# Gated slot attention stage: query projection, first tap and convolution moved one unit further ahead, with a double-buffered query tile

A Trainium2 kernel in raw Bass, reviewed for correctness before it was run.

## The reference

~~~python
import numpy as np
import jax
import jax.numpy as jnp
def _softmax(x, axis=-1):
    return jax.nn.softmax(x, axis=axis)
def _gelu(x):
    return jax.nn.gelu(x, approximate=True)
def _silu(x):
    return jax.nn.silu(x)
def _sigmoid(x):
    return jax.nn.sigmoid(x)
def _layernorm(x, axis=-1, eps=1e-05):
    m = jnp.mean(x, axis=axis, keepdims=True)
    v = jnp.var(x, axis=axis, keepdims=True)
    return (x - m) / jnp.sqrt(v + eps)
def _scatter_add(tgt, idx, src, axis=0):
    return tgt.at[idx].add(src)
def _segment_sum(src, seg, n):
    return jax.ops.segment_sum(src, seg, n)
kernel_name = 'mk_decoder_preln_d1_seqx_r8_06e241'
def setup_inputs(seed: int=0):
    np.random.seed(seed)
    _w = jnp.asarray
    def _rec_inputs():
        import jax
        import jax.numpy as jnp
        _rk = jax.random.key(seed)
        x = -0.0003929 + 0.9999 * jax.random.normal(jax.random.fold_in(_rk, 1), (32, 64, 256), jnp.float32)
        _lenS = 64 - jax.random.randint(jax.random.fold_in(_rk, 7), (32,), 0, max(1, 64 // 4) + 1, jnp.int32)
        _lenS2 = 64 - jax.random.randint(jax.random.fold_in(_rk, 8), (32,), 0, max(1, 64 // 4) + 1, jnp.int32)
        _ctx_1024P = jax.random.normal(jax.random.fold_in(_rk, 11), (32, 16, 128), jnp.float32)
        _ctx_1024c = jax.random.dirichlet(jax.random.fold_in(_rk, 511), 0.3 * jnp.ones((16,), jnp.float32), (32, 64))
        _ctx_1024t = jnp.einsum('bsk,bkd->bsd', _ctx_1024c, _ctx_1024P)
        _ctx_1024t = _ctx_1024t * jax.lax.rsqrt(jnp.mean(jnp.square(_ctx_1024t)) + 1e-12) * 0.953939
        ctx_1024 = 0.000227908 + 0.99994 * (_ctx_1024t + 0.3 * jax.random.normal(jax.random.fold_in(_rk, 611), (32, 64, 128), jnp.float32))
        return (x, ctx_1024)
    x, ctx_1024 = _rec_inputs()
    def _L0_attn_setup():
        import jax, jax.numpy as jnp
        import numpy as np
        B, T, HID = (1, 128, 256)
        H, DK, DV, M, KW = (16, 128, 128, 128, 4)
        SCALE = DK ** (-0.5)
        EPS = 1e-05
        def short_conv(x, w):
            K = w.shape[1]
            xp = jnp.pad(x, ((0, 0), (K - 1, 0), (0, 0)))
            t = x.shape[1]
            y = sum((xp[:, i:i + t] * w[:, i] for i in range(K)))
            return jax.nn.silu(y)
        def l2norm(x):
            return x * jax.lax.rsqrt(jnp.sum(x * x, axis=-1, keepdims=True) + 1e-06)
        def gsa2_scan(q, k, v, w, g, beta):
            b = q.shape[0]
            tm = lambda x: jnp.moveaxis(x, 1, 0)
            Sk0 = jnp.zeros((b, H, DK, M), q.dtype)
            Sv0 = jnp.zeros((b, H, M, DV), q.dtype)
            def step(carry, xs):
                Sk, Sv = carry
                q_t, k_t, v_t, w_t, g_t, b_t = xs
                gt = jnp.exp(g_t)
                bw = b_t[:, :, None] * w_t
                Sk = Sk * gt[:, :, None, :] + k_t[..., :, None] * bw[:, :, None, :]
                Sv = Sv * gt[..., None] + bw[..., None] * v_t[:, :, None, :]
                s = jnp.einsum('bhd,bhdm->bhm', q_t, Sk) * SCALE
                a = jax.nn.softmax(s, axis=-1)
                o_t = jnp.einsum('bhm,bhmd->bhd', a, Sv)
                return ((Sk, Sv), o_t)
            (_, _), o = jax.lax.scan(step, (Sk0, Sv0), (tm(q), tm(k), tm(v), tm(w), tm(g), tm(beta)))
            return jnp.moveaxis(o, 0, 1)
        key = jax.random.key(seed)
        ks = jax.random.split(key, 16)
        s = 0.02
        return {'hidden_states': jax.random.normal(ks[0], (B, T, HID), jnp.float32), 'Wq': jax.random.normal(ks[1], (HID, H * DK), jnp.float32) * s, 'Wk': jax.random.normal(ks[2], (HID, H * DK), jnp.float32) * s, 'Wv': jax.random.normal(ks[3], (HID, H * DV), jnp.float32) * s, 'Ww': jax.random.normal(ks[4], (HID, H * M), jnp.float32) * s, 'cq': jax.random.normal(ks[5], (H * DK, KW), jnp.float32) * 0.2, 'ck': jax.random.normal(ks[6], (H * DK, KW), jnp.float32) * 0.2, 'cv': jax.random.normal(ks[7], (H * DV, KW), jnp.float32) * 0.2, 'Wf1': jax.random.normal(ks[8], (HID, DV), jnp.float32) * s, 'Wf2': jax.random.normal(ks[9], (DV, H * M), jnp.float32) * s, 'Wb': jax.random.normal(ks[10], (HID, H), jnp.float32) * s, 'Wg1': jax.random.normal(ks[11], (HID, DV), jnp.float32) * s, 'Wg2': jax.random.normal(ks[12], (DV, H * DV), jnp.float32) * s, 'bg2': jnp.zeros((H * DV,), jnp.float32), 'norm_w': jnp.ones((DV,), jnp.float32), 'Wo': jax.random.normal(ks[13], (H * DV, HID), jnp.float32) * s}
    _L0_attn_all = _L0_attn_setup()
    _L0_attn_in = {k: v for k, v in _L0_attn_all.items() if k in ('Wq', 'Wk', 'Wv', 'Ww', 'cq', 'ck', 'cv', 'Wf1', 'Wf2', 'Wb', 'Wg1', 'Wg2', 'bg2', 'norm_w', 'Wo')}
    del _L0_attn_all
    def _L0_xattn_setup():
        import jax, jax.numpy as jnp
        import numpy as np
        EPS = 1e-05
        def rmsnorm(x, g, eps=EPS):
            var = jnp.mean(jnp.square(x), axis=-1, keepdims=True)
            return x * jax.lax.rsqrt(var + eps) * g
        key = jax.random.key(seed)
        ks = jax.random.split(key, 8)
        B, Sq, Skv = (2, 512, 64)
        dim, cdim, H, D = (256, 128, 16, 128)
        inner = H * D
        s = lambda f: 1.0 / np.sqrt(f)
        return {'hidden_states': jax.random.normal(ks[0], (B, Sq, dim), jnp.float32), 'encoder_hidden_states': jax.random.normal(ks[1], (B, Skv, cdim), jnp.float32), 'Wq': jax.random.normal(ks[2], (dim, inner), jnp.float32) * s(dim), 'Wk': jax.random.normal(ks[3], (cdim, inner), jnp.float32) * s(cdim), 'Wv': jax.random.normal(ks[4], (cdim, inner), jnp.float32) * s(cdim), 'Wo': jax.random.normal(ks[5], (inner, dim), jnp.float32) * s(inner), 'gq': jnp.ones((D,), jnp.float32), 'gk': jnp.ones((D,), jnp.float32)}
    _L0_xattn_all = _L0_xattn_setup()
    _L0_xattn_in = {k: v for k, v in _L0_xattn_all.items() if k in ('Wq', 'Wk', 'Wv', 'Wo', 'gq', 'gk')}
    del _L0_xattn_all
    def _L0_ffn_setup():
        import jax, jax.numpy as jnp
        import numpy as np
        B, S, D, E, TOPK = (4, 256, 256, 8, 2)
        key = jax.random.key(seed)
        k1, k2, k3 = jax.random.split(key, 3)
        x = jax.random.normal(k1, (B, S, D), dtype=jnp.float32)
        gate_w = jax.random.normal(k2, (E, D), dtype=jnp.float32) * 0.02
        expert_w = jax.random.normal(k3, (E, D, D), dtype=jnp.float32) / np.sqrt(D)
        expert_b = jnp.zeros((E, D), dtype=jnp.float32)
        return {'x': x, 'gate_w': gate_w, 'expert_w': expert_w, 'expert_b': expert_b}
    _L0_ffn_all = _L0_ffn_setup()
    _L0_ffn_in = {k: v for k, v in _L0_ffn_all.items() if k in ('gate_w', 'expert_w', 'expert_b')}
    del _L0_ffn_all
    return {'x': x, 'ctx_1024': ctx_1024, 'L0_attn_Wq': _L0_attn_in['Wq'], 'L0_attn_Wk': _L0_attn_in['Wk'], 'L0_attn_Wv': _L0_attn_in['Wv'], 'L0_attn_Ww': _L0_attn_in['Ww'], 'L0_attn_cq': _L0_attn_in['cq'], 'L0_attn_ck': _L0_attn_in['ck'], 'L0_attn_cv': _L0_attn_in['cv'], 'L0_attn_Wf1': _L0_attn_in['Wf1'], 'L0_attn_Wf2': _L0_attn_in['Wf2'], 'L0_attn_Wb': _L0_attn_in['Wb'], 'L0_attn_Wg1': _L0_attn_in['Wg1'], 'L0_attn_Wg2': _L0_attn_in['Wg2'], 'L0_attn_bg2': _L0_attn_in['bg2'], 'L0_attn_norm_w': _L0_attn_in['norm_w'], 'L0_attn_Wo': _L0_attn_in['Wo'], 'L0_xattn_Wq': _L0_xattn_in['Wq'], 'L0_xattn_Wk': _L0_xattn_in['Wk'], 'L0_xattn_Wv': _L0_xattn_in['Wv'], 'L0_xattn_Wo': _L0_xattn_in['Wo'], 'L0_xattn_gq': _L0_xattn_in['gq'], 'L0_xattn_gk': _L0_xattn_in['gk'], 'L0_ffn_gate_w': _L0_ffn_in['gate_w'], 'L0_ffn_expert_w': _L0_ffn_in['expert_w'], 'L0_ffn_expert_b': _L0_ffn_in['expert_b']}
def reference(x, ctx_1024, L0_attn_Wq, L0_attn_Wk, L0_attn_Wv, L0_attn_Ww, L0_attn_cq, L0_attn_ck, L0_attn_cv, L0_attn_Wf1, L0_attn_Wf2, L0_attn_Wb, L0_attn_Wg1, L0_attn_Wg2, L0_attn_bg2, L0_attn_norm_w, L0_attn_Wo, L0_xattn_Wq, L0_xattn_Wk, L0_xattn_Wv, L0_xattn_Wo, L0_xattn_gq, L0_xattn_gk, L0_ffn_gate_w, L0_ffn_expert_w, L0_ffn_expert_b):
    import jax
    import jax.numpy as jnp
    def _L0_attn_ref(hidden_states, Wq, Wk, Wv, Ww, cq, ck, cv, Wf1, Wf2, Wb, Wg1, Wg2, bg2, norm_w, Wo):
        import jax, jax.numpy as jnp
        import numpy as np
        B, T, HID = (1, 128, 256)
        H, DK, DV, M, KW = (16, 128, 128, 128, 4)
        SCALE = DK ** (-0.5)
        EPS = 1e-05
        def short_conv(x, w):
            K = w.shape[1]
            xp = jnp.pad(x, ((0, 0), (K - 1, 0), (0, 0)))
            t = x.shape[1]
            y = sum((xp[:, i:i + t] * w[:, i] for i in range(K)))
            return jax.nn.silu(y)
        def l2norm(x):
            return x * jax.lax.rsqrt(jnp.sum(x * x, axis=-1, keepdims=True) + 1e-06)
        def gsa2_scan(q, k, v, w, g, beta):
            b = q.shape[0]
            tm = lambda x: jnp.moveaxis(x, 1, 0)
            Sk0 = jnp.zeros((b, H, DK, M), q.dtype)
            Sv0 = jnp.zeros((b, H, M, DV), q.dtype)
            def step(carry, xs):
                Sk, Sv = carry
                q_t, k_t, v_t, w_t, g_t, b_t = xs
                gt = jnp.exp(g_t)
                bw = b_t[:, :, None] * w_t
                Sk = Sk * gt[:, :, None, :] + k_t[..., :, None] * bw[:, :, None, :]
                Sv = Sv * gt[..., None] + bw[..., None] * v_t[:, :, None, :]
                s = jnp.einsum('bhd,bhdm->bhm', q_t, Sk) * SCALE
                a = jax.nn.softmax(s, axis=-1)
                o_t = jnp.einsum('bhm,bhmd->bhd', a, Sv)
                return ((Sk, Sv), o_t)
            (_, _), o = jax.lax.scan(step, (Sk0, Sv0), (tm(q), tm(k), tm(v), tm(w), tm(g), tm(beta)))
            return jnp.moveaxis(o, 0, 1)
        h = hidden_states
        q = short_conv(h @ Wq, cq)
        k = short_conv(h @ Wk, ck)
        v = short_conv(h @ Wv, cv)
        w = short_conv(h @ Ww, cv)
        g = jax.nn.log_sigmoid(h @ Wf1 @ Wf2)
        beta = jax.nn.sigmoid(h @ Wb)
        rs = lambda x, d: x.reshape(x.shape[0], x.shape[1], -1, d)
        q, k = (rs(q, DK), rs(k, DK))
        v = rs(v, DV)
        w = l2norm(rs(w, M))
        g = rs(g, M)
        o = gsa2_scan(q, k, v, w, g, beta)
        gate = rs(h @ Wg1 @ Wg2 + bg2, DV)
        o = o * jax.lax.rsqrt(jnp.mean(o * o, axis=-1, keepdims=True) + EPS)
        o = o * norm_w * jax.nn.sigmoid(gate)
        o = o.reshape(o.shape[0], o.shape[1], -1)
        return o @ Wo
    def _L0_xattn_ref(hidden_states, encoder_hidden_states, Wq, Wk, Wv, Wo, gq, gk):
        import jax, jax.numpy as jnp
        import numpy as np
        EPS = 1e-05
        def rmsnorm(x, g, eps=EPS):
            var = jnp.mean(jnp.square(x), axis=-1, keepdims=True)
            return x * jax.lax.rsqrt(var + eps) * g
        B, Sq, _ = hidden_states.shape
        Skv = encoder_hidden_states.shape[1]
        D = gq.shape[0]
        H = Wq.shape[1] // D
        scale = 1.0 / np.sqrt(D)
        q = (hidden_states @ Wq).reshape(B, Sq, H, D)
        k = (encoder_hidden_states @ Wk).reshape(B, Skv, H, D)
        v = (encoder_hidden_states @ Wv).reshape(B, Skv, H, D)
        q = rmsnorm(q, gq)
        k = rmsnorm(k, gk)
        scores = jnp.einsum('bqhd,bkhd->bhqk', q, k) * scale
        attn = jax.nn.softmax(scores, axis=-1)
        out = jnp.einsum('bhqk,bkhd->bqhd', attn, v)
        out = out.reshape(B, Sq, H * D)
        return out @ Wo
    def _L0_ffn_ref(x, gate_w, expert_w, expert_b):
        import jax, jax.numpy as jnp
        import numpy as np
        B, S, D, E, TOPK = (4, 256, 256, 8, 2)
        batch_shape = x.shape[:-1]
        xf = x.reshape(-1, x.shape[-1])
        T = xf.shape[0]
        logits = jnp.einsum('td,ed->te', xf, gate_w)
        top_w, top_i = jax.lax.top_k(logits, TOPK)
        top_w = jax.nn.softmax(top_w.astype(jnp.float32), axis=-1).astype(x.dtype)
        gates = jnp.zeros((T, logits.shape[-1]), dtype=x.dtype)
        gates = gates.at[jnp.arange(T)[:, None], top_i].set(top_w)
        y = jnp.einsum('td,edo->eto', xf, expert_w) + expert_b[:, None, :]
        out = jnp.einsum('te,eto->to', gates, y)
        return out.reshape(*batch_shape, -1)
    x = x + _L0_attn_ref(_layernorm(x, axis=-1), L0_attn_Wq, L0_attn_Wk, L0_attn_Wv, L0_attn_Ww, L0_attn_cq, L0_attn_ck, L0_attn_cv, L0_attn_Wf1, L0_attn_Wf2, L0_attn_Wb, L0_attn_Wg1, L0_attn_Wg2, L0_attn_bg2, L0_attn_norm_w, L0_attn_Wo)
    x = x + _L0_xattn_ref(_layernorm(x, axis=-1), ctx_1024, L0_xattn_Wq, L0_xattn_Wk, L0_xattn_Wv, L0_xattn_Wo, L0_xattn_gq, L0_xattn_gk)
    x = x + _L0_ffn_ref(_layernorm(x, axis=-1), L0_ffn_gate_w, L0_ffn_expert_w, L0_ffn_expert_b)
    return x
_drawn_inputs = setup_inputs
def setup_inputs(seed=0):
    import zlib
    import numpy as np
    out = dict(_drawn_inputs(seed))
    spreads = {'L0_attn_bg2': (0.0, 0.1),
     'L0_attn_norm_w': (1.0, 0.2),
     'L0_xattn_gq': (1.0, 0.2),
     'L0_xattn_gk': (1.0, 0.2),
     'L0_ffn_expert_b': (0.0, 0.1)}
    factors = {'L0_attn_Wq': 8.0,
     'L0_attn_Wk': 8.0,
     'L0_attn_cq': 8.0,
     'L0_attn_ck': 8.0,
     'L0_attn_Wf1': 3.938,
     'L0_attn_Wf2': 5.581,
     'L0_attn_Wg1': 2.855,
     'L0_attn_Wg2': 2.882}
    for name, (base, spread) in spreads.items():
        noise = np.random.default_rng([zlib.crc32(name.encode()), seed]).standard_normal(out[name].shape)
        drawn = base * np.exp(spread * noise) if base else spread * noise
        out[name] = jnp.asarray(drawn.astype(out[name].dtype))
    for name, factor in factors.items():
        out[name] = (out[name] * factor).astype(out[name].dtype)
    return out
~~~

## The kernel before

This version passed the check below.

Parts that the change does not touch are left out, as marked.

~~~python
from contextlib import ExitStack, contextmanager
import numpy as np
import concourse.bass as bass
from concourse import mybir
F32 = mybir.dt.float32
BF16 = mybir.dt.bfloat16
ALU = mybir.AluOpType
ACT = mybir.ActivationFunctionType
AX = mybir.AxisListType
P = 128
B, T, HID = 32, 64, 256
TOKENS = B * T
CDIM = 128
H = 16
KH = HID // P
PAIRS = TOKENS // P
G = 512
NP = G // P
NS = G // T
GROUPS = TOKENS // G
UNITS = GROUPS * H
TAPS = 4
E = 8
TOPK = 2
EPS = 1e-5
L2EPS = 1e-6
SCALE = float(P) ** -0.5
W_Q, W_K, W_V, W_W = (n * KH * P for n in range(4))
W_F2 = 4 * KH * P
W_G2 = W_F2 + P
W_CONV = W_G2 + P
W_BIAS = W_CONV + 4 * TAPS
W_HEAD = W_BIAS + 1
X_Q, X_K, X_V = 0, KH * P, KH * P + P
X_HEAD = KH * P + 2 * P
# ... lines 36 to 46 left out
def stage_semaphores(nc):
    with ExitStack() as ctx:
        used = []
        def sem(name):
            used.append(ctx.enter_context(nc.semaphore(name)))
            return used[-1]
        yield sem
        with nc.Block() as block:
            @block.sync
            def _(sp):
                for s in used:
                    sp.sem_clear(s)
def layernorm_block(nc, sems, tag, x_all, xT_all, ident, load=None):
    with ExitStack() as ctx:
        def sb(name, shape, dt=F32):
            return ctx.enter_context(nc.sbuf_tensor(f"{tag}_{name}", shape, dt))
# ... lines 63 to 70 left out
        turned = [ctx.enter_context(nc.psum_tensor(f"{tag}_turned{k}", [P, G], F32)) for k in range(2 * KH)]
# ... lines 72 to 81 left out
        @block.sync
        def _(sp):
            if load is not None:
                for dst, src in load:
                    sp.dma_start(dst, src).then_inc(loaded, 16)
        @block.vector
        def _(dve):
            dve.memset(eps[:], EPS).then_inc(eps_set, 1)
            if load is not None:
                dve.wait_ge(loaded, 16 * len(load))
            for p in range(PAIRS):
                dve.bn_stats(stats[:, p, :], x_all[:, p, :]).then_inc(stats_done, 1)
# ... lines 94 to 129 left out
def lowrank_block(nc, sems, xT_all, f1T, g1T, beta, Wf1g1, Wb, ident, small):
    with ExitStack() as ctx:
        def sb(name, shape, dt=F32):
            return ctx.enter_context(nc.sbuf_tensor(name, shape, dt))
# ... lines 134 to 136 left out
        banks = [ctx.enter_context(nc.psum_tensor(f"low{k}", [P, G], F32)) for k in range(3)]
        beta_ps = ctx.enter_context(nc.psum_tensor("beta_ps", [P, PAIRS, H], F32))
# ... lines 139 to 176 left out
            dve.tensor_copy(beta.rearrange("p g h q -> p g q h"),
                            beta_ps[:].rearrange("p (g q) h -> p g q h", g=GROUPS)).then_inc(beta_done, 1)
def gsa_block(nc, sems, w_heads, x_all, xT_all, f1T, g1T, beta, Wo, consts):
    ident, span, causal = consts
    with ExitStack() as ctx:
        def sb(name, shape, dt=F32):
            return ctx.enter_context(nc.sbuf_tensor(name, shape, dt))
        def psum(name, shape, dt=F32):
            return ctx.enter_context(nc.psum_tensor(name, shape, dt))
        def sem(name):
            return sems(name)
        hw = [sb(f"head_weights{i}", [P, W_HEAD]) for i in range(2)]
        q, k, v, w = (sb(f"{n}_chan", [P, G]) for n in "qkvw")
        f1 = sb("f1_static", [P, G])
        glog = sb("glog", [P, G])
        gtmp = sb("gtmp", [P, G])
        expD = sb("expD", [P, G])
        expDneg = sb("expDneg", [P, G])
        gate = [sb(f"gate{i}", [P, G]) for i in range(2)]
        w2 = sb("w2", [P, G])
        wdec = [sb(f"wdec{i}", [P, G]) for i in range(2)]
        wdec_tok = sb("wdec_tok", [P, G])
        v_tok = [sb(f"v_tok{i}", [P, G]) for i in range(2)]
        qk = sb("qk", [P, G])
        score = sb("score", [P, G])
# ... lines 202 to 218 left out
        Z = sb("Z", [P, NP])
# ... lines 220 to 223 left out
        rho = sb("rho", [P, NP])
        bank0, bank1, bank2, bank3, bank4, bank5 = (psum(f"bank{n}", [P, G]) for n in range(6))
        outacc = [psum(f"outacc{n}", [P, 2, HID]) for n in range(2)]
        primed = {
            "tensor": "xq xk xv xw gx gate_x dtok dchan wsq att wdecT vT scores pdecT pv o oT wo",
            "scalar": "tapq tapk tapv tapw gabs gexp gln decay ndecay gate_th siluq siluk siluv siluw lnw_s rw_s "
                      "wdec_tok_s v_tok_s exps pdec_chan_s osq_s lny_s rho_s",
            "vector": "convq convk convv convw glog_s coef_s qk_s score_s smax_s nmax_s Zeps_s y_s mix_s "
                      "o_tok_s o_chan_s",
            "gpsimd": "w2_s wdec_s f1_s hbias_s pdec_s",
        }
        S = {n: sem(n) for names in primed.values() for n in names.split()}
# ... lines 236 to 239 left out
        CONV = TAPS - 1
# ... lines 241 to 245 left out
        def before(n, times=1):
            return times * n + 1
        def two_before(n):
            return n
        def run_units(eng, front, merged, group_start=None, group_end=None):
            front(0, 0)
            merged(-1, None, 1, outputs=False)
            with eng.Fori(0, GROUPS) as g:
                if group_start is not None:
                    group_start(g)
                with eng.Fori(0, H // 2) as j:
                    for par in range(2):
                        merged(g * H + j * 2 + par, j * 2 + par, par)
                if group_end is not None:
                    group_end(g)
        def pairs(t):
            return t[:].rearrange("p (q c) -> p q c", q=NP)
        def pc(t, p):
            return t[:, p * P:(p + 1) * P]
        @block.sync
        def _(sp):
            def load(n, h, par):
                sp.dma_start(hw[par][:], w_heads[h]).then_inc(weights_in[par], 16)
            load(0, 0, 0)
            load(1, 1, 1)
            with sp.Fori(0, UNITS // 2) as m:
                for par in range(2):
                    n = 2 * m + par
                    sp.wait_ge(S["gate_x"], done(n))
                    sp.wait_ge(S["hbias_s"], done(n))
                    sp.wait_ge(S["convw"], done(n, CONV))
                    load(n + 2, (n + 2) % H, par)
        @block.gpsimd
        def _(pool):
            prime(pool, "gpsimd")
            pool.memset(ones[:], 1.0).then_inc(consts_set, 1)
            pool.memset(half[:], 0.5).then_inc(consts_set, 1)
            pool.memset(l2eps[:], L2EPS).then_inc(consts_set, 1)
            pool.memset(zeros[:], 0.0).then_inc(consts_set, 1)
            pool.wait_ge(consts_set, 4)
            def front(n, par):
                pool.wait_ge(S["gx"], before(n))
                pool.tensor_copy(f1[:], f1T[:, bass.ts(n // H, G)]).then_inc(S["f1_s"], 1)
                pool.wait_ge(weights_in[par], 16 * (n // 2 + 1))
                pool.wait_ge(S["gate_th"], before(n))
                pool.tensor_tensor(hbias[:], hw[par][:, W_BIAS:W_BIAS + 1], half[:], ALU.mult)\
                    .then_inc(S["hbias_s"], 1)
            def merged(b, h, par, outputs=True):
                a, apar, n = b + 1, 1 - par, b + 2
                pool.wait_ge(S["siluw"], done(a))
                pool.wait_ge(S["wsq"], before(a))
                pool.tensor_tensor(w2[:], w[:], w[:], ALU.mult).then_inc(S["w2_s"], 1)
                pool.wait_ge(S["ndecay"], done(a))
                if outputs:
                    pool.wait_ge(S["pv"], two_before(a))
                pool.tensor_tensor(wdec[apar][:], w[:], expDneg[:], ALU.mult).then_inc(S["wdec_s"], 1)
                front(n, par)
                pool.wait_ge(S["exps"], done(a, NP))
# ... lines 304 to 307 left out
        def _(pe):
            prime(pe, "tensor")
            pe.wait_ge(consts_set, 4)
            def project(n, par, bank, w_col, step):
# ... lines 312 to 315 left out
                last.then_inc(S[step], 1)
            def f_q(n, par):
                pe.wait_ge(weights_in[par], 16 * (n // 2 + 1))
                pe.wait_ge(S["convv"], before(n, CONV))
                project(n, par, bank0, W_Q, "xq")
            def f_k(n, par):
                pe.wait_ge(S["convw"], before(n, CONV))
                project(n, par, bank1, W_K, "xk")
            def f_v(n, par):
                pe.wait_ge(S["convq"], done(n, CONV))
                project(n, par, bank0, W_V, "xv")
            def f_w(n, par):
                pe.wait_ge(S["convk"], done(n, CONV))
                project(n, par, bank1, W_W, "xw")
            def f_decay_logits(n, par):
                pe.wait_ge(S["f1_s"], done(n))
                pe.wait_ge(S["v_tok_s"], before(n))
                for p in range(NP):
                    last = pe.matmul(pc(bank5, p), pc(f1, p), hw[par][:, W_F2:W_F2 + P], start=True, stop=True)
                last.then_inc(S["gx"], 1)
            def f_decays(n, par):
                pe.wait_ge(S["glog_s"], done(n))
                for p in range(NP):
                    last = pe.matmul(pc(bank5, p), pc(glog, p), span, start=True, stop=True)
                last.then_inc(S["dchan"], 1)
                pe.wait_ge(S["score_s"], before(n))
                pe.matmul(bank2[:], span, glog[:], start=True, stop=True).then_inc(S["dtok"], 1)
            def f_gate(n, par, outputs=True):
                if outputs:
                    pe.wait_ge(S["o_tok_s"], two_before(n))
                cols = bass.ts(n // H, G)
                if not outputs:
                    pe.wait_ge(S["gate_th"], before(n))
                pe.matmul(bank4[:], hw[par][:, W_G2:W_G2 + P], g1T[:, cols], start=True, stop=True)\
                    .then_inc(S["gate_x"], 1)
            def front(n, par):
                f_q(n, par)
                f_k(n, par)
                f_decay_logits(n, par)
                f_v(n, par)
                f_w(n, par)
                f_decays(n, par)
                f_gate(n, par, outputs=False)
            def merged(b, h, par, outputs=True):
                a, apar, n = b + 1, 1 - par, b + 2
                pe.wait_ge(S["siluk"], done(a))
                pe.wait_ge(S["siluq"], done(a))
                pe.wait_ge(S["decay"], done(a))
                for p in range(NP):
                    last = pe.matmul(pc(bank2, p), pc(k, p), pc(q, p), start=True, stop=True)
                last.then_inc(S["att"], 1)
                if outputs:
                    pe.wait_ge(S["pdec_s"], done(b))
                    pe.wait_ge(S["o_chan_s"], before(b))
                    for p in range(NP):
                        last = pe.transpose(pc(bank3, p), pc(pdec, p), ident)
                    last.then_inc(S["pdecT"], 1)
                f_q(n, par)
                pe.wait_ge(S["w2_s"], done(a))
                pe.wait_ge(S["ndecay"], done(a))
                for p in range(NP):
                    last = pe.matmul(pc(bank5, p), pc(w2, p), ones[:], start=True, stop=True)
                last.then_inc(S["wsq"], 1)
                if outputs:
                    pe.wait_ge(S["pdec_chan_s"], done(b))
                    for s0 in range(0, G, T):
                        rows, p0 = s0 % P, s0 // P * P
                        t_halves = pdec_chan[:, p0:p0 + P].rearrange("m (u v t) -> m v u t", u=2, v=2)
                        o_halves = bank3[:, p0:p0 + P].rearrange("m (u v t) -> m v u t", u=2, v=2)
                        pe.matmul(o_halves[rows:rows + T, 1], wdec[par][:, s0:s0 + T], t_halves[:, 1],
                                  start=True, stop=True)
                        last = pe.matmul(o_halves[rows:rows + T // 2, 0], wdec[par][:, s0:s0 + T // 2],
                                         t_halves[:, 0], start=True, stop=True)
                    last.then_inc(S["pv"], 1)
                pe.wait_ge(S["wdec_s"], done(a))
                pe.wait_ge(S["lnw_s"], done(a))
                for p in range(NP):
                    last = pe.transpose(pc(bank5, p), pc(wdec[apar], p), ident)
                last.then_inc(S["wdecT"], 1)
                f_k(n, par)
                pe.wait_ge(S["qk_s"], done(a))
                pe.wait_ge(S["wdec_tok_s"], done(a))
                for p in range(NP):
                    last = pe.matmul(pc(bank2, p), pc(qk, p), pc(wdec_tok, p), start=True, stop=True)
                last.then_inc(S["scores"], 1)
                if outputs:
                    pe.wait_ge(S["mix_s"], done(b))
                    pe.wait_ge(S["gate_th"], done(a))
                    for p in range(NP):
                        last = pe.matmul(pc(bank4, p), pc(mix, p), pc(v_tok[par], p), start=True, stop=True)
                    last.then_inc(S["o"], 1)
                pe.wait_ge(S["siluv"], done(a))
                for p in range(NP):
                    last = pe.transpose(pc(bank5, p), pc(v, p), ident)
                last.then_inc(S["vT"], 1)
                f_v(n, par)
                f_decay_logits(n, par)
                f_w(n, par)
                if outputs:
                    pe.wait_ge(S["o_tok_s"], done(b))
                    for p in range(NP):
                        last = pe.transpose(pc(bank3, p), pc(o_tok, p), ident)
                    last.then_inc(S["oT"], 1)
                f_decays(n, par)
                f_gate(n, par, outputs)
                if outputs:
                    pe.wait_ge(S["o_chan_s"], done(b))
                    for p in range(NP):
                        last = pe.matmul(outacc[p // 2][:, p % 2, :], pc(o_chan, p), Wo[:, bass.ts(h, HID)],
                                         start=False, stop=False, skip_group_check=True)
                    last.then_inc(S["wo"], 1)
            def group_start(g):
                pe.wait_ge(group_out, g + 1)
                for n in range(2):
                    pe.matmul(outacc[n][:].rearrange("p a c -> p (a c)"), zeros[:, 0:P], zeros[:],
                              start=True, stop=False, skip_group_check=True)
            run_units(pe, front, merged, group_start=group_start)
        @block.scalar
        def _(act):
            prime(act, "scalar")
            act.wait_ge(consts_set, 4)
            def tap(n, par, bank, dst, col, x_step, conv_step, free_waits):
                act.wait_ge(S[x_step], done(n))
                for s in free_waits:
                    act.wait_ge(S[s], before(n))
                c = W_CONV + TAPS * col + TAPS - 1
                act.activation(dst[:], bank[:], ACT.Copy, scale=hw[par][:, c:c + 1])\
                    .then_inc(S[conv_step], 1)
            def f_tapq(n, par):
                tap(n, par, bank0, q, 0, "xq", "tapq", ["att"])
            def f_tapk(n, par):
                tap(n, par, bank1, k, 1, "xk", "tapk", ["att"])
            def f_tapv(n, par):
                tap(n, par, bank0, v, 2, "xv", "tapv", ["vT"])
            def f_tapw(n, par):
                tap(n, par, bank1, w, 3, "xw", "tapw", ["w2_s", "wdec_s"])
            def f_log_sigmoid(n, par):
                act.wait_ge(S["gx"], done(n))
                act.wait_ge(S["glog_s"], before(n))
                act.activation(gtmp[:], bank5[:], ACT.Abs).then_inc(S["gabs"], 1)
                act.wait_ge(S["gabs"], done(n))
                act.activation(gtmp[:], gtmp[:], ACT.Exp, scale=-1.0).then_inc(S["gexp"], 1)
                act.wait_ge(S["gexp"], done(n))
                act.activation(gtmp[:], gtmp[:], ACT.Ln, bias=1.0).then_inc(S["gln"], 1)
            def f_decays(n, par):
                act.wait_ge(S["dchan"], done(n))
                act.wait_ge(S["wdec_s"], before(n))
                act.activation(expDneg[:], bank5[:], ACT.Exp, scale=-1.0).then_inc(S["ndecay"], 1)
                act.wait_ge(S["dtok"], done(n))
                act.wait_ge(S["pdec_s"], before(n))
                act.activation(expD[:], bank2[:], ACT.Exp).then_inc(S["decay"], 1)
            def f_silus(n, par, outputs):
                act.preload_act_table_set("silu_and_others")
                for t, c, s in ((w, "convw", "siluw"), (k, "convk", "siluk"), (q, "convq", "siluq"),
                                (v, "convv", "siluv")):
                    act.wait_ge(S[c], done(n, CONV))
                    act.activation(t[:], t[:], ACT.Silu).then_inc(S[s], 1)
                act.wait_ge(S["gate_x"], done(n))
                act.wait_ge(S["hbias_s"], done(n))
                if outputs:
                    act.wait_ge(S["o_chan_s"], two_before(n))
                act.activation(gate[par][:], bank4[:], ACT.Tanh, bias=hbias[:], scale=0.5).then_inc(S["gate_th"], 1)
                act.preload_act_table_set("natural_log_exp_and_others")
            def front(n, par):
                f_tapq(n, par)
                f_tapk(n, par)
                f_log_sigmoid(n, par)
                f_tapv(n, par)
                f_tapw(n, par)
                f_decays(n, par)
                f_silus(n, par, outputs=False)
            def merged(b, h, par, outputs=True):
                a, apar, n = b + 1, 1 - par, b + 2
                if outputs:
                    act.wait_ge(S["pdecT"], done(b))
                    act.wait_ge(S["pv"], before(b))
                    act.copy(pdec_chan[:], bank3[:]).then_inc(S["pdec_chan_s"], 1)
                f_tapq(n, par)
                act.wait_ge(S["wsq"], done(a))
                act.activation(lnw[:], pairs(bank5)[:, :, 0], ACT.Ln, bias=l2eps[:]).then_inc(S["lnw_s"], 1)
                act.wait_ge(S["lnw_s"], done(a))
                act.wait_ge(S["coef_s"], before(a))
                act.activation(rw[:], lnw[:], ACT.Exp, scale=-0.5).then_inc(S["rw_s"], 1)
                act.wait_ge(S["wdecT"], done(a))
                act.wait_ge(S["scores"], before(a))
                act.copy(wdec_tok[:], bank5[:]).then_inc(S["wdec_tok_s"], 1)
                f_tapk(n, par)
                act.wait_ge(S["vT"], done(a))
                if outputs:
                    act.wait_ge(S["o"], two_before(a))
                act.copy(v_tok[apar][:], bank5[:]).then_inc(S["v_tok_s"], 1)
                if outputs:
                    act.wait_ge(S["o"], done(b))
                    act.wait_ge(S["y_s"], before(b))
                    for p in range(NP):
                        act.activation(pc(osq, p), pc(bank4, p), ACT.Square, accum_out=ssq[:, p:p + 1])\
                            .then_inc(S["osq_s"], 1)
                act.wait_ge(S["nmax_s"], done(a))
                act.wait_ge(S["pdec_s"], before(a))
                act.wait_ge(S["Zeps_s"], before(a))
                for p in range(NP):
                    act.activation(pc(probs, p), pc(score, p), ACT.Exp, bias=nmax[:, p:p + 1], scale=SCALE,
                                   accum_out=Z[:, p:p + 1]).then_inc(S["exps"], 1)
                f_tapv(n, par)
                if outputs:
                    act.wait_ge(S["y_s"], done(b))
                    act.activation(lny[:], y[:], ACT.Ln).then_inc(S["lny_s"], 1)
                    act.wait_ge(S["lny_s"], done(b))
                    act.wait_ge(S["o_tok_s"], before(b))
                    act.activation(rho[:], lny[:], ACT.Exp, scale=-0.5).then_inc(S["rho_s"], 1)
                f_log_sigmoid(n, par)
                f_tapw(n, par)
                f_decays(n, par)
                f_silus(n, par, outputs)
            run_units(act, front, merged)
        @block.vector
        def _(dve):
            prime(dve, "vector")
            dve.sem_inc(group_out, 1)
            dve.wait_ge(consts_set, 4)
            def conv(n, par, bank, dst, col, tap_step, conv_step):
                x3 = bank[:].rearrange("p (s t) -> p s t", s=NS)
                d3 = dst[:].rearrange("p (s t) -> p s t", s=NS)
                dve.wait_ge(S[tap_step], done(n))
                for shift in range(1, TAPS):
                    if shift > 1:
                        dve.wait_ge(S[conv_step], before(n, CONV) + shift - 1)
                    c = W_CONV + TAPS * col + TAPS - 1 - shift
                    dve.scalar_tensor_tensor(out=d3[:, :, shift:T], in0=x3[:, :, 0:T - shift],
                                             scalar=hw[par][:, c:c + 1], in1=d3[:, :, shift:T],
                                             op0=ALU.mult, op1=ALU.add).then_inc(S[conv_step], 1)
            def f_convq(n, par):
                conv(n, par, bank0, q, 0, "tapq", "convq")
            def f_convk(n, par):
                conv(n, par, bank1, k, 1, "tapk", "convk")
            def f_convv(n, par):
                conv(n, par, bank0, v, 2, "tapv", "convv")
            def f_convw(n, par):
                conv(n, par, bank1, w, 3, "tapw", "convw")
            def f_glog(n, par):
                dve.wait_ge(S["gln"], done(n))
                dve.wait_ge(S["dchan"], before(n))
                dve.wait_ge(S["dtok"], before(n))
                dve.scalar_tensor_tensor(out=glog[:], in0=bank5[:], scalar=0.0, in1=gtmp[:], op0=ALU.min,
                                         op1=ALU.subtract).then_inc(S["glog_s"], 1)
            def beta_of(i):
                return beta.rearrange("p g h q -> p (g h q)")[:, bass.ts(i, NP)]
            def front(n, par):
                f_convq(n, par)
                f_convk(n, par)
                f_convv(n, par)
                f_glog(n, par)
                f_convw(n, par)
            def merged(b, h, par, outputs=True):
                a, apar, n = b + 1, 1 - par, b + 2
                f_convq(n, par)
                if outputs:
                    dve.wait_ge(S["pv"], done(b))
                    dve.wait_ge(S["o"], before(b))
                    for p in range(NP):
                        last = dve.scalar_tensor_tensor(out=pc(mix, p), in0=pc(bank3, p),
                                                        scalar=coef[par][:, p:p + 1], in1=causal,
                                                        op0=ALU.mult, op1=ALU.mult)
                    last.then_inc(S["mix_s"], 1)
                dve.wait_ge(S["rw_s"], done(a))
                if outputs:
                    dve.wait_ge(S["mix_s"], two_before(a))
                dve.tensor_tensor(coef[apar][:], rw[:], beta_of(a), ALU.mult).then_inc(S["coef_s"], 1)
                dve.wait_ge(S["coef_s"], done(a))
                dve.wait_ge(S["att"], done(a))
                dve.wait_ge(S["scores"], before(a))
                for p in range(NP):
                    last = dve.scalar_tensor_tensor(out=pc(qk, p), in0=pc(bank2, p), scalar=coef[apar][:, p:p + 1],
                                                    in1=causal, op0=ALU.mult, op1=ALU.mult)
                last.then_inc(S["qk_s"], 1)
                f_convk(n, par)
                dve.wait_ge(S["scores"], done(a))
                dve.wait_ge(S["exps"], before(a, NP))
                dve.tensor_tensor(score[:], bank2[:], expD[:], ALU.mult).then_inc(S["score_s"], 1)
                dve.wait_ge(S["score_s"], done(a))
                dve.tensor_reduce(smax[:], pairs(score), AX.X, ALU.max).then_inc(S["smax_s"], 1)
# ... lines 597 to 606 left out
                if outputs:
                    dve.wait_ge(S["y_s"], two_before(a))
                dve.scalar_tensor_tensor(out=Zeps[apar][:], in0=Z[:], scalar=4.0 * EPS, in1=Z[:], op0=ALU.mult,
                                         op1=ALU.mult).then_inc(S["Zeps_s"], 1)
                if outputs:
                    dve.wait_ge(S["rho_s"], done(b))
                    dve.wait_ge(S["oT"], before(b))
                    for p in range(NP):
                        last = dve.tensor_scalar(pc(o_tok, p), pc(bank4, p), rho[:, p:p + 1], None, ALU.mult)
                    last.then_inc(S["o_tok_s"], 1)
                f_glog(n, par)
                f_convw(n, par)
                if outputs:
                    dve.wait_ge(S["oT"], done(b))
                    dve.wait_ge(S["gate_th"], done(b))
                    dve.wait_ge(S["wo"], before(b))
                    dve.scalar_tensor_tensor(out=o_chan[:], in0=gate[par][:], scalar=1.0, in1=bank3[:],
                                             op0=ALU.add, op1=ALU.mult).then_inc(S["o_chan_s"], 1)
            def group_end(g):
                dve.wait_ge(S["wo"], before(g * H + H))
                for m in range(2):
                    xs = x_all[:, bass.ds(g * NP + 2 * m, 2), :]
                    last = dve.tensor_tensor(xs, xs, outacc[m][:], ALU.add)
                last.then_inc(group_out, 1)
            run_units(dve, front, merged, group_end=group_end)
def context_block(nc, sems, ctx_all, ctxT, gqk, xT_pad, ident, load):
    with ExitStack() as ctx:
        def sem(name):
            return sems(name)
        banks = [ctx.enter_context(nc.psum_tensor(f"ctx_turned{k}", [P, G], F32)) for k in range(2)]
        gq_gk = ctx.enter_context(nc.sbuf_tensor("gq_gk", [P, 2], F32))
# ... lines 638 to 643 left out
        @block.sync
        def _(sp):
            for dst, src in load:
                sp.dma_start(gq_gk[:] if dst is None else dst, src).then_inc(loaded, 16)
        @block.gpsimd
        def _(pool):
# ... lines 650 to 652 left out
        def _(pe):
            pe.wait_ge(loaded, 16 * len(load))
            for g in range(GROUPS):
                if g >= 2:
# ... lines 657 to 666 left out
        def _(dve):
            dve.wait_ge(loaded, 16 * len(load))
            dve.tensor_tensor(gqk[:], gq_gk[:, 0:1], gq_gk[:, 1:2], ALU.mult).then_inc(gqk_done, 1)
def cross_block(nc, sems, w_heads, x_all, xT_all, ctxT, gqk, Wo, ident):
    with ExitStack() as ctx:
        def sb(name, shape, dt=F32):
            return ctx.enter_context(nc.sbuf_tensor(f"x_{name}", shape, dt))
        def psum(name, shape, dt=F32):
            return ctx.enter_context(nc.psum_tensor(f"x_{name}", shape, dt))
# ... lines 676 to 698 left out
        Z = sb("Z", [P, NP])
        rZ = sb("rZ", [P, NP])
        bank0, bank1, bank2, bank3, bank4, bank5 = (psum(f"bank{n}", [P, G]) for n in range(6))
        outacc = [psum(f"outacc{n}", [P, 2, HID]) for n in range(2)]
        primed = {
            "tensor": "xq xk xv qss kT scores probsT o wo",
            "scalar": "q_s q2_s ksq_s lnk lnq rkq exps wide_chan_s o_chan_s v_s k_s",
            "vector": "score_s smax_s sub_s Z_s rZ_s wide_s k_tok_s rq_s",
            "gpsimd": "ctxg_s",
        }
        S = {n: sem(n) for names in primed.values() for n in names.split()}
# ... lines 710 to 720 left out
        def run_units(eng, front, merged, group_start=None, group_end=None):
            front(0, 0)
            with eng.Fori(0, GROUPS) as g:
                if group_start is not None:
                    group_start(g)
                with eng.Fori(0, H // 2) as j:
                    for par in range(2):
                        merged(g * H + j * 2 + par, j * 2 + par, par)
                if group_end is not None:
                    group_end(g)
        def pc(t, p):
            return t[:, p * P:(p + 1) * P]
        def over(t, n):
            return t.unsqueeze(2).broadcast_to([P, NP, n])
        @block.sync
        def _(sp):
            def load(n, h, par):
                sp.dma_start(hw[par][:], w_heads[h]).then_inc(weights_in[par], 16)
            load(0, 0, 0)
            load(1, 1, 1)
            with sp.Fori(0, UNITS // 2 - 1) as m:
                for par in range(2):
                    n = 2 * m + par
                    sp.wait_ge(S["xv"], done(n))
                    load(n + 2, (n + 2) % H, par)
            sp.wait_ge(S["xv"], done(UNITS - 2))
            load(UNITS, 0, 0)
        @block.gpsimd
# ... lines 749 to 761 left out
        def _(pe):
            prime(pe, "tensor")
            pe.wait_ge(consts_set, 4)
            def f_q(n, par):
                pe.wait_ge(weights_in[par], 16 * (n // 2 + 1))
                pe.wait_ge(S["lnq"], before(n))
                for kk in range(KH):
                    last = pe.matmul(bank0[:], hw[par][:, X_Q + kk * P:X_Q + (kk + 1) * P],
                                     xT_all[:, kk, bass.ts(n // H, G)], start=(kk == 0), stop=(kk == KH - 1))
                last.then_inc(S["xq"], 1)
            def f_k(n, par):
                pe.wait_ge(S["ctxg_s"], done(n))
# ... lines 774 to 837 left out
        def _(act):
            act.preload_act_table_set("natural_log_exp_and_others")
            prime(act, "scalar")
            act.wait_ge(consts_set, 4)
            def f_q(n, par):
                act.wait_ge(S["xq"], done(n))
                act.wait_ge(S["scores"], before(n))
                act.copy(q[:], bank0[:]).then_inc(S["q_s"], 1)
                act.wait_ge(S["qss"], before(n))
                act.activation(q2[:], bank0[:], ACT.Square).then_inc(S["q2_s"], 1)
            def f_ksq(n, par):
                act.wait_ge(S["xk"], done(n))
# ... lines 850 to 879 left out
            def merged(i, h, par):
# ... lines 881 to 891 left out
                act.wait_ge(S["wo"], before(i))
                act.copy(o_chan[:], bank2[:]).then_inc(S["o_chan_s"], 1)
                f_v(n, npar)
                f_k(n, npar)
# ... lines 896 to 937 left out
def experts_block(nc, sems, x_all, xT_all, gate_w, experts, expert_b, lower, ident, load, out_view):
    EP = E // 2
    RING = 4
    with ExitStack() as ctx:
        def sb(name, shape, dt=F32):
            return ctx.enter_context(nc.sbuf_tensor(f"e_{name}", shape, dt))
        def psum(name, shape, dt=F32):
            return ctx.enter_context(nc.psum_tensor(f"e_{name}", shape, dt))
# ... lines 946 to 956 left out
        Z = sb("Z", [P, NP])
# ... lines 958 to 971 left out
        S = {n: sem(n) for names in primed.values() for n in names.split()}
# ... lines 973 to 975 left out
        YS = NP * EP
# ... lines 977 to 985 left out
        @block.sync
        def _(sp):
            for dst, src in load:
                sp.dma_start(dst, src).then_inc(loaded, 16)
            with sp.Fori(0, GROUPS) as g:
                sp.wait_ge(S["y_s"], done(g, 2 * YS))
                sp.dma_start(out_view[:, bass.ds(g * NP, NP), :], x_all[:, bass.ds(g * NP, NP), :])\
                    .then_inc(stored, 16)
            sp.wait_ge(stored, 16 * GROUPS)
        @block.gpsimd
        def _(pool):
# ... lines 997 to 1003 left out
        def _(pe):
            prime(pe, "tensor")
            pe.wait_ge(loaded, 16 * len(load))
            with pe.Fori(0, GROUPS // 2) as m:
                for par in range(2):
# ... lines 1009 to 1049 left out
        def _(dve):
            prime(dve, "vector")
            dve.wait_ge(loaded, 16 * len(load))
            theirs = logits[:].unsqueeze(2).broadcast_to([P, NP, E, E])
            own = logits[:].unsqueeze(3).broadcast_to([P, NP, E, E])
# ... lines 1055 to 1103 left out
def decoder_layer(nc, ins, outs):
    with ExitStack() as ctx:
        def sb(name, shape, dt=F32):
            return ctx.enter_context(nc.sbuf_tensor(name, shape, dt))
# ... lines 1108 to 1113 left out
        with ExitStack() as stage:
            sems = stage.enter_context(stage_semaphores(nc))
            def st(name, shape, dt=F32):
                return stage.enter_context(nc.sbuf_tensor(name, shape, dt))
# ... lines 1118 to 1141 left out
        with ExitStack() as stage:
            sems = stage.enter_context(stage_semaphores(nc))
            def st(name, shape, dt=F32):
                return stage.enter_context(nc.sbuf_tensor(name, shape, dt))
# ... lines 1146 to 1155 left out
        with ExitStack() as stage:
            sems = stage.enter_context(stage_semaphores(nc))
            def st(name, shape, dt=F32):
                return stage.enter_context(nc.sbuf_tensor(name, shape, dt))
# ... lines 1160 to 1194 left out
def kernel(**inputs):
# ... lines 1196 to 1199 left out
    for name, a in layout(inputs).items():
        a = np.ascontiguousarray(a)
        arrays[f"in_{name}"] = a
        aps[name] = nc.dram_tensor(f"in_{name}", a.shape, mybir.dt.from_np(a.dtype), kind="ExternalInput").ap()
    out = nc.dram_tensor("out_0", (B, T, HID), F32, kind="ExternalOutput").ap()
# ... lines 1205 to 1208 left out
~~~

## The change

The query path of each (group, head) unit now runs one unit earlier. Its projection, first tap and convolution are issued at the end of the previous unit's front, so the start of `merged` no longer waits on them. To allow that, `q` becomes two tiles picked by parity, and the tap waits for the attention matmul two units back. The decay matmuls also go ahead of the `oT` transposes. One more weight load after the loop feeds the extra query projection at the tail.

~~~diff
--- before.py
+++ after.py
@@ -185,9 +185,10 @@
             return ctx.enter_context(nc.psum_tensor(name, shape, dt))
         def sem(name):
             return sems(name)
         hw = [sb(f"head_weights{i}", [P, W_HEAD]) for i in range(2)]
-        q, k, v, w = (sb(f"{n}_chan", [P, G]) for n in "qkvw")
+        q = [sb(f"q_chan{i}", [P, G]) for i in range(2)]
+        k, v, w = (sb(f"{n}_chan", [P, G]) for n in "kvw")
         f1 = sb("f1_static", [P, G])
         glog = sb("glog", [P, G])
         gtmp = sb("gtmp", [P, G])
         expD = sb("expD", [P, G])
@@ -274,8 +275,12 @@
                     sp.wait_ge(S["gate_x"], done(n))
                     sp.wait_ge(S["hbias_s"], done(n))
                     sp.wait_ge(S["convw"], done(n, CONV))
                     load(n + 2, (n + 2) % H, par)
+            sp.wait_ge(S["gate_x"], done(UNITS))
+            sp.wait_ge(S["hbias_s"], done(UNITS))
+            sp.wait_ge(S["convw"], done(UNITS, CONV))
+            load(UNITS + 2, 0, 0)
         @block.gpsimd
         def _(pool):
             prime(pool, "gpsimd")
             pool.memset(ones[:], 1.0).then_inc(consts_set, 1)
@@ -353,25 +358,25 @@
                 f_k(n, par)
                 f_decay_logits(n, par)
                 f_v(n, par)
                 f_w(n, par)
+                f_q(n + 1, 1 - par)
                 f_decays(n, par)
                 f_gate(n, par, outputs=False)
             def merged(b, h, par, outputs=True):
                 a, apar, n = b + 1, 1 - par, b + 2
                 pe.wait_ge(S["siluk"], done(a))
                 pe.wait_ge(S["siluq"], done(a))
                 pe.wait_ge(S["decay"], done(a))
                 for p in range(NP):
-                    last = pe.matmul(pc(bank2, p), pc(k, p), pc(q, p), start=True, stop=True)
+                    last = pe.matmul(pc(bank2, p), pc(k, p), pc(q[apar], p), start=True, stop=True)
                 last.then_inc(S["att"], 1)
                 if outputs:
                     pe.wait_ge(S["pdec_s"], done(b))
                     pe.wait_ge(S["o_chan_s"], before(b))
                     for p in range(NP):
                         last = pe.transpose(pc(bank3, p), pc(pdec, p), ident)
                     last.then_inc(S["pdecT"], 1)
-                f_q(n, par)
                 pe.wait_ge(S["w2_s"], done(a))
                 pe.wait_ge(S["ndecay"], done(a))
                 for p in range(NP):
                     last = pe.matmul(pc(bank5, p), pc(w2, p), ones[:], start=True, stop=True)
@@ -410,14 +415,15 @@
                 last.then_inc(S["vT"], 1)
                 f_v(n, par)
                 f_decay_logits(n, par)
                 f_w(n, par)
+                f_q(n + 1, apar)
+                f_decays(n, par)
                 if outputs:
                     pe.wait_ge(S["o_tok_s"], done(b))
                     for p in range(NP):
                         last = pe.transpose(pc(bank3, p), pc(o_tok, p), ident)
                     last.then_inc(S["oT"], 1)
-                f_decays(n, par)
                 f_gate(n, par, outputs)
                 if outputs:
                     pe.wait_ge(S["o_chan_s"], done(b))
                     for p in range(NP):
@@ -440,10 +446,12 @@
                     act.wait_ge(S[s], before(n))
                 c = W_CONV + TAPS * col + TAPS - 1
                 act.activation(dst[:], bank[:], ACT.Copy, scale=hw[par][:, c:c + 1])\
                     .then_inc(S[conv_step], 1)
-            def f_tapq(n, par):
-                tap(n, par, bank0, q, 0, "xq", "tapq", ["att"])
+            def f_tapq(n, par, first=False):
+                if not first:
+                    act.wait_ge(S["att"], two_before(n))
+                tap(n, par, bank0, q[par], 0, "xq", "tapq", [])
             def f_tapk(n, par):
                 tap(n, par, bank1, k, 1, "xk", "tapk", ["att"])
             def f_tapv(n, par):
                 tap(n, par, bank0, v, 2, "xv", "tapv", ["vT"])
@@ -465,9 +473,9 @@
                 act.wait_ge(S["pdec_s"], before(n))
                 act.activation(expD[:], bank2[:], ACT.Exp).then_inc(S["decay"], 1)
             def f_silus(n, par, outputs):
                 act.preload_act_table_set("silu_and_others")
-                for t, c, s in ((w, "convw", "siluw"), (k, "convk", "siluk"), (q, "convq", "siluq"),
+                for t, c, s in ((w, "convw", "siluw"), (k, "convk", "siluk"), (q[par], "convq", "siluq"),
                                 (v, "convv", "siluv")):
                     act.wait_ge(S[c], done(n, CONV))
                     act.activation(t[:], t[:], ACT.Silu).then_inc(S[s], 1)
                 act.wait_ge(S["gate_x"], done(n))
@@ -476,22 +484,22 @@
                     act.wait_ge(S["o_chan_s"], two_before(n))
                 act.activation(gate[par][:], bank4[:], ACT.Tanh, bias=hbias[:], scale=0.5).then_inc(S["gate_th"], 1)
                 act.preload_act_table_set("natural_log_exp_and_others")
             def front(n, par):
-                f_tapq(n, par)
+                f_tapq(n, par, first=True)
                 f_tapk(n, par)
                 f_log_sigmoid(n, par)
                 f_tapv(n, par)
                 f_tapw(n, par)
+                f_tapq(n + 1, 1 - par)
                 f_decays(n, par)
                 f_silus(n, par, outputs=False)
             def merged(b, h, par, outputs=True):
                 a, apar, n = b + 1, 1 - par, b + 2
                 if outputs:
                     act.wait_ge(S["pdecT"], done(b))
                     act.wait_ge(S["pv"], before(b))
                     act.copy(pdec_chan[:], bank3[:]).then_inc(S["pdec_chan_s"], 1)
-                f_tapq(n, par)
                 act.wait_ge(S["wsq"], done(a))
                 act.activation(lnw[:], pairs(bank5)[:, :, 0], ACT.Ln, bias=l2eps[:]).then_inc(S["lnw_s"], 1)
                 act.wait_ge(S["lnw_s"], done(a))
                 act.wait_ge(S["coef_s"], before(a))
@@ -524,8 +532,9 @@
                     act.wait_ge(S["o_tok_s"], before(b))
                     act.activation(rho[:], lny[:], ACT.Exp, scale=-0.5).then_inc(S["rho_s"], 1)
                 f_log_sigmoid(n, par)
                 f_tapw(n, par)
+                f_tapq(n + 1, apar)
                 f_decays(n, par)
                 f_silus(n, par, outputs)
             run_units(act, front, merged)
         @block.vector
@@ -544,9 +553,9 @@
                     dve.scalar_tensor_tensor(out=d3[:, :, shift:T], in0=x3[:, :, 0:T - shift],
                                              scalar=hw[par][:, c:c + 1], in1=d3[:, :, shift:T],
                                              op0=ALU.mult, op1=ALU.add).then_inc(S[conv_step], 1)
             def f_convq(n, par):
-                conv(n, par, bank0, q, 0, "tapq", "convq")
+                conv(n, par, bank0, q[par], 0, "tapq", "convq")
             def f_convk(n, par):
                 conv(n, par, bank1, k, 1, "tapk", "convk")
             def f_convv(n, par):
                 conv(n, par, bank0, v, 2, "tapv", "convv")
@@ -565,11 +574,11 @@
                 f_convk(n, par)
                 f_convv(n, par)
                 f_glog(n, par)
                 f_convw(n, par)
+                f_convq(n + 1, 1 - par)
             def merged(b, h, par, outputs=True):
                 a, apar, n = b + 1, 1 - par, b + 2
-                f_convq(n, par)
                 if outputs:
                     dve.wait_ge(S["pv"], done(b))
                     dve.wait_ge(S["o"], before(b))
                     for p in range(NP):
@@ -621,8 +630,9 @@
                     dve.wait_ge(S["gate_th"], done(b))
                     dve.wait_ge(S["wo"], before(b))
                     dve.scalar_tensor_tensor(out=o_chan[:], in0=gate[par][:], scalar=1.0, in1=bank3[:],
                                              op0=ALU.add, op1=ALU.mult).then_inc(S["o_chan_s"], 1)
+                f_convq(n + 1, apar)
             def group_end(g):
                 dve.wait_ge(S["wo"], before(g * H + H))
                 for m in range(2):
                     xs = x_all[:, bass.ds(g * NP + 2 * m, 2), :]
~~~

## The check

The check is the build for the chip, then a run in the instruction-level simulator with its race detector on. The run must end, and the outputs must be finite and agree with the reference within bounds. The ways it can end:

A. it passes
B. a data race: two accesses to the same memory (SBUF, PSUM or DRAM) that nothing orders, a PSUM bank conflict among them
C. a semaphore race: a wait that different increments can meet, or an increment or clear that is not ordered with a wait and can change what the wait sees
D. deadlock or hang: instructions wait on each other for ever, whether the build finds the cycle, the simulator stops, or the run times out
E. NaN or inf turns up in an output or on the way
F. wrong values: finite, but they differ from the reference by more than the check allows
G. a read of memory that was never written or still holds another tile's data, or an access out of bounds
H. the build refuses the kernel: no space, an operand or instruction that the hardware rules do not allow, or a check of the builder such as low-precision accumulation
I. the chip stops the program with an error

## The review, before the run

The counts below take 64 units, a priming value of 1 on each stage semaphore, `before(n)` = n+1 and `two_before(n)` = n. `done` is not shown; n+2 is inferred from these.

**`q[0]`/`q[1]`.** In `merged`, a = b+1 and n+1 = b+3 share parity `apar`, so `tapq(n+1)` overwrites unit a's tile. Its last reader is `att(a)`, which reads `q[apar]`. ScalarE waits `act.wait_ge(S["att"], two_before(n))`, called with n+1, so the value is n+1: `att(a)` done. `att(a)` waited for `siluq(a)`, which waited for `convq(a)`, so the older writes are ordered too. In `front(0,0)`, `tapq(0)` skips the wait and `tapq(1)` waits for 1, which priming meets. The Silu uses `q[par]` for n, which matches the next trip's `q[apar]`.

**`bank0`.** The order is xq(n+1), tapq, convq, xv(n+1), tapv, convv, xq(n+2). `f_q(n+1)` waits `S["convv"]` at `before(n+1, CONV)`, so `convv(n)` is finished. `f_v(n+1)` waits `done` on `convq`. `conv` waits for its tap, so ScalarE and VectorE do not read the bank together.

**`hw` weights.** `f_k` has no weight wait of its own. `f_q(n)` ran earlier on TensorE and waited for the same load. The refill for n+2 still waits on `gate_x`, `hbias_s` and `convw` of n, which come after every read of unit n's weights. `f_q(n+1)` needs load n+1, released by unit n-1's events in the previous trip, so there is no cycle.

**Tail.** The last trip is b=63, n=65, and it calls `f_q(66, 0)`. It waits `weights_in[0]` ≥ 16·(33+1) = 544. Units 0 to 64 give 33 loads on that semaphore and `load(UNITS + 2, 0, 0)` gives the 34th. Its waits on unit 64 are met in the trip b=62. TensorE waits for this load, so no DMA is left open. Head 0 instead of head 2 is harmless, because unit 66's query is never consumed. Its column block is 66//16 = 4, the same block that units 64 and 65 already used in the passing version.

**Deadlock, trip by trip.**
- TensorE: vT(a), xv(n), gx(n), xw(n), xq(n+1), dchan/dtok(n), oT(b), gate_x(n), wo(b).
- ScalarE: tapv(n), rho(b), log-sigmoid(n), tapw(n), tapq(n+1), decays(n), silus(n).
- VectorE: convv(n) (in the omitted lines before `Zeps`), o_tok(b), glog(n), convw(n), o_chan(b), convq(n+1).

xq(n+1) needs convv(n), which needs xv(n). dchan(n) needs glog(n), which follows o_tok(b). oT(b) then feeds o_chan(b), and VectorE reaches convq(n+1) after tapq(n+1). Every edge points backwards in these lists. `merged(-1)` follows the same order; `tapq(2)` there waits for `att(0)`, already issued.

**Ordering lost by the moves.** The old `f_convq` at the top of VectorE's `merged` implied progress on ScalarE. The steps after it carry explicit waits: mix on `pv` and `o`, coef on `rw_s`, qk on `att` and `scores`. `score` reads `expD`, and `att(a)` waited for `decay(a)`. On TensorE, wsq still waits for `ndecay(a)` before reusing `bank5`.

**`oT` after `f_decays`.** They use different banks (3 against 5 and 2). dtok keeps its `score_s` wait, gate_x keeps its `o_tok_s` wait.

**Semaphores.** `convq`, `tapq` and `xq` gain one unit, with the same single producer each. Unit 66's final `convq` increments have no waiter, as `gate_th(65)` already had none.

**Space and values.** One extra [128, 512] fp32 tile is 2 KiB per partition. A rough sum of the stage, including a guess for omitted tiles, is about 150 KiB; the Trainium skill's page "SBUF — State Buffer" gives about 208 KiB usable. The tap writes the whole tile before the convolution adds, so nothing is read unwritten. The arithmetic per unit is unchanged.

The least trusted place is the tail, where the extra load and unit 66 must agree; the counts match.

A 93%, B 2%, C 1%, D 2%, E 0.3%, F 0.7%, G 0.5%, H 0.4%, I 0.1%

Forecast: A

## The result

The version passed the check.

## An earlier try

An earlier version of this change deadlocked:

~~~text
DeadlockException: Deadlock detected!
simulate(): machine quiescent with 6 timeline(s) still parked — deadlock:
  core 0 I-1188: parked on SemWait { wait: SyncWait { sync_type: semaphore, id: 115, ant_name: Some("xq"), wait_mode: sem_ge_reg, wait_value: None, wait_reg: Some("Activation_tmp_1185") }, receive_overhead_ns: 8 }
  core 0 I-1190: parked on DeviceAcquire { device: Engine { engine: Activation, component: WAIT_STAGE }, role: OTHER, parts: DeviceParts { mask: 65535, mode: 0 } }
  core 0 I-1502: parked on SemWait { wait: SyncWait { sync_type: semaphore, id: 131, ant_name: Some("oT"), wait_mode: sem_ge_reg, wait_value: None, wait_reg: Some("DVE_tmp_1342") }, receive_overhead_ns: 11 }
  core 0 I-1557: parked on SemWait { wait: SyncWait { sync_type: semaphore, id: 97, ant_name: Some("barrier_Pool_Activation_PE_DVE_SP_release"), wait_mode: sem_ge_imm, wait_value: Some(1), wait_reg: None }, receive_overhead_ns: 0 }
  core 0 I-1559: parked on SemWait { wait: SyncWait { sync_type: semaphore, id: 96, ant_name: Some("barrier_Pool_Activation_PE_DVE_SP_gather"), wait_mode: sem_ge_imm, wait_value: Some(4), wait_reg: None }, receive_overhead_ns: 8 }
[cut]
~~~

From that version to this one:

~~~diff
--- before.py
+++ after.py
@@ -270,18 +270,22 @@
             load(0, 0, 0)
             load(1, 1, 1)
             with sp.Fori(0, UNITS // 2) as m:
                 for par in range(2):
                     n = 2 * m + par
                     sp.wait_ge(S["gate_x"], done(n))
                     sp.wait_ge(S["hbias_s"], done(n))
                     sp.wait_ge(S["convw"], done(n, CONV))
                     load(n + 2, (n + 2) % H, par)
+            sp.wait_ge(S["gate_x"], done(UNITS))
+            sp.wait_ge(S["hbias_s"], done(UNITS))
+            sp.wait_ge(S["convw"], done(UNITS, CONV))
+            load(UNITS + 2, 0, 0)
         @block.gpsimd
         def _(pool):
             prime(pool, "gpsimd")
             pool.memset(ones[:], 1.0).then_inc(consts_set, 1)
             pool.memset(half[:], 0.5).then_inc(consts_set, 1)
             pool.memset(l2eps[:], L2EPS).then_inc(consts_set, 1)
             pool.memset(zeros[:], 0.0).then_inc(consts_set, 1)
             pool.wait_ge(consts_set, 4)
             def front(n, par):
~~~

## Which parts matter

Each of these was run through the same check:

- the change without its part at lines 189 to 278 (from `q, k, v, w = (sb(f"{n}_chan", [P, G]) for n in "qkvw")`) of the kernel before: was refused by the build ("IndexError: too many indices for AP: access pattern is 1-dimensional, but 2 were indexed /   line 433, in _: run_units(pe, front, merged, group_start=group_start) /   line 252, in run_units: merged(-1, None, 1, outputs=False)")

## Why

**The tail load, decided by a run.** In the last trip b = 63, so n = 65, `par` is 1 and `apar` is 0. `f_q(n + 1, apar)` becomes `f_q(66, 0)`. Its `pe.wait_ge(weights_in[par], 16 * (n // 2 + 1))` asks for 16·34 = 544 on `weights_in[0]`.

The loads on that semaphore are `load(0, 0, 0)` plus one per trip of `sp.Fori(0, UNITS // 2)`: 1 + 32 = 33, or 528. The earlier try had only these and deadlocked. Adding `load(UNITS + 2, 0, 0)` with its three waits is the only difference to the version that passed.

The printed parked timelines fit. On TensorE `f_q(n + 1, apar)` stands before `f_decays` and the `oT` transposes. ScalarE's `f_tapq(n + 1, apar)` waits for `xq`, which that projection would have raised. VectorE waits for `oT`, which stands behind it. The list is cut, and no line parked on `weights_in` is among those printed, so TensorE's own wait follows from the count and the one-part difference.

The added load cannot wait on itself. It needs `gate_x`, `hbias_s` and `convw` of unit 64. Those are raised in trip b = 62, and TensorE asks for 544 only one trip later. They also stand after the last reads of unit 64's weights in `hw[0]`.

**The query tiles.** Unit n+1 has the parity of unit a = n−1, so `tapq(n+1)` overwrites the tile that `att(a)` reads through `pc(q[apar], p)`. Called with n+1, `act.wait_ge(S["att"], two_before(n))` waits for n+1. With the priming value of 1, that means units 0 to n−1 are finished, `att(a)` among them.

Had `["att"]` stayed in `tap` with `before(n)`, the wait would ask for `att(n)`. On ScalarE `f_tapq(n + 1, apar)` stands before `f_silus(n, par, outputs)`, and `att(n)` waits for `siluq(n)`, so the engines would form a circle (not run). With one tile, `tapq(n+1)` would overwrite unit n's query before its Silu and `att(n)` (not run).

The run without lines 189 to 278 does not show this. There `q[apar]` indexed a single tensor, and the build stopped with an `IndexError` while TensorE's `merged` was traced. It shows only that the later edits need the pair of tiles.

**bank0.** The hand-over order is xq(n+1), tapq, convq, xv(n+1), tapv, convv. `pe.wait_ge(S["convv"], before(n, CONV))`, called for n+1, means 3(n+1)+1: all three convolution steps of unit n. `f_v` waits `S["convq"]` at `done(n, CONV)`. `conv` waits for the tap, so TensorE, ScalarE and VectorE take the bank in turn.

**Order across engines.** xq(n+1) needs convv(n). TensorE issues xv(n) before xq(n+1), and ScalarE issues tapv(n) before tapq(n+1). VectorE reaches convq(n+1) last in `merged`, after `o_chan(b)`. TensorE's `oT(b)` for that step stands behind `f_decays(n, par)`, which needs `glog_s`, and VectorE raises that earlier. The place of `f_convv` on VectorE is in omitted lines; the pass shows that it fits.

**Not settled.** No run isolates the move of `f_decays` ahead of `oT`. None compares speed.

## On a chip

No run on a chip is shown, so neither the gain in time nor the behaviour under real engine timing is known. The Trainium skill's page "PSUM — Partial Sum Buffer" says that two engines on one bank and quadrant at once raise an error and spoil data; by the code, every hand-over of `bank0` is held by a semaphore wait.

## The review in hindsight

The forecast was right. The step that decided it was the count at the tail: `f_q(66, 0)` "waits `weights_in[0]` ≥ 16·(33+1) = 544", the first load and the loop's 32 give 33, and `load(UNITS + 2, 0, 0)` "gives the 34th". The review also checked that the three waits before that load are met one trip earlier, in b = 62, so the load depends on nothing behind it. It named the tail as the place deserving least trust, and the earlier try broke exactly there.

The second useful step was taking the `att` wait with n+1 put in and comparing it with the unit that last read the same parity. That closed the overwrite. The same value asks for `att(a)` and not `att(n)`, which also rules out the circle on ScalarE, though the review does not name that circle.

The deadlock walk used explicit lists per engine in code order and stated that `convv` on VectorE lies in omitted lines. The space figure was marked as a rough sum with a guess. No real flaw stands out.

## What to carry to other kernels

When a stage is moved one unit further ahead, the last trip asks for one unit more than before. Put that index into every wait it passes and count the producer's increments to the end of its loop: here 33 loads against a wait for 34 deadlocked, and one added load made it pass. An added tail load must itself wait for the last readers of the buffer it refills, and those waits must not depend on work that stands behind the consumer's wait for that load.
